# A change to a kernel

A Trainium2 kernel in raw Bass. Each change is traced through the code before it is run; then its result is given, and at the end why.

## The inputs

From the reference program:

~~~python
kernel_name = 'mk_seq_preln_d1_jaxref_r4_17151c'
_drawn_inputs = setup_inputs
def setup_inputs(seed: int=0):
    np.random.seed(seed)
    _w = jnp.asarray
    def _L0_attn_setup():
        import jax, jax.numpy as jnp
        import numpy as np
        DIM_MODEL = 512
        DQK = 64
        DV = 64
        NUM_HEADS = 32
        NUM_GROUPS = 8
        H_PER_G = NUM_HEADS // NUM_GROUPS
        ROPE_THETA = 10000.0
        RMS_EPS = 1e-06
        def _rope(x):
            d = x.shape[-1]
            s = x.shape[-2]
            inv_freq = 1.0 / ROPE_THETA ** (jnp.arange(0, d, 2, dtype=jnp.float32) / d)
            ang = jnp.arange(s, dtype=jnp.float32)[:, None] * inv_freq[None, :]
            cos, sin = (jnp.cos(ang), jnp.sin(ang))
            x1, x2 = (x[..., :d // 2], x[..., d // 2:])
            return jnp.concatenate([x1 * cos - x2 * sin, x2 * cos + x1 * sin], axis=-1)
        key = jax.random.key(seed)
        k1, k2, k3 = jax.random.split(key, 3)
        b, s = (2, 512)
        concat = NUM_HEADS * DQK + NUM_GROUPS * (DQK + DV)
        x = jax.random.normal(k1, (b, s, DIM_MODEL), dtype=jnp.float32)
        w_in = jax.random.normal(k2, (concat, DIM_MODEL), dtype=jnp.float32) * DIM_MODEL ** (-0.5)
        w_out = jax.random.normal(k3, (DIM_MODEL, NUM_HEADS * DV), dtype=jnp.float32) * (NUM_HEADS * DV) ** (-0.5)
        rms_w = jnp.ones((DIM_MODEL,), dtype=jnp.float32)
        return {'x': x, 'w_in': w_in, 'w_out': w_out, 'rms_w': rms_w}
    _L0_attn_in = _L0_attn_setup()
    def _L0_ffn_setup():
        import jax, jax.numpy as jnp
        import numpy as np
        D_MODEL = 512
        D_EXPERT = 2048
        EPS = 1e-08
        def ternary_quant(w):
            scale = jnp.mean(jnp.abs(w)) + EPS
            q = jnp.clip(jnp.round(w / scale), -1.0, 1.0) * scale
            return w + jax.lax.stop_gradient(q - w)
        key = jax.random.key(seed)
        k_x, k_up, k_gate, k_down = jax.random.split(key, 4)
        std_in = 1.0 / np.sqrt(D_MODEL)
        std_exp = 1.0 / np.sqrt(D_EXPERT)
        return {'x': jax.random.normal(k_x, (4, 512, D_MODEL), dtype=jnp.float32), 'W_up': jax.random.normal(k_up, (D_EXPERT, D_MODEL), dtype=jnp.float32) * std_in, 'W_gate': jax.random.normal(k_gate, (D_EXPERT, D_MODEL), dtype=jnp.float32) * std_in, 'W_down': jax.random.normal(k_down, (D_MODEL, D_EXPERT), dtype=jnp.float32) * std_exp}
    _L0_ffn_in = _L0_ffn_setup()
    _d = {'L0_attn_x': _L0_attn_in['x'], 'L0_attn_w_in': _L0_attn_in['w_in'], 'L0_attn_w_out': _L0_attn_in['w_out'], 'L0_attn_rms_w': _L0_attn_in['rms_w'], 'L0_ffn_W_up': _L0_ffn_in['W_up'], 'L0_ffn_W_gate': _L0_ffn_in['W_gate'], 'L0_ffn_W_down': _L0_ffn_in['W_down']}
    _x0 = _d['L0_attn_x']
    _d['L0_attn_x'] = jax.random.normal(jax.random.fold_in(jax.random.key(seed), 1), (1, 2048, 512), dtype=_x0.dtype)
    del _x0
    return _d
def setup_inputs(seed=0):
    import zlib
    import numpy as np
    out = dict(_drawn_inputs(seed))
    spreads = {'L0_attn_rms_w': (1.0, 0.6)}
    factors = {}
    for name, (base, spread) in spreads.items():
        noise = np.random.default_rng([zlib.crc32(name.encode()), seed]).standard_normal(out[name].shape)
        drawn = base * np.exp(spread * noise) if base else spread * noise
        out[name] = jnp.asarray(drawn.astype(out[name].dtype))
    for name, factor in factors.items():
        out[name] = (out[name] * factor).astype(out[name].dtype)
    return out
~~~

## The kernel

This version passes the check below. Parts that the changes do not touch are left out, as marked.

~~~python
import math
from contextlib import ExitStack
import numpy as np
import concourse.bass as bass
from concourse import mybir
F32 = mybir.dt.float32
F16 = mybir.dt.float16
BF16 = mybir.dt.bfloat16
ALU = mybir.AluOpType
ACT = mybir.ActivationFunctionType
AX = mybir.AxisListType
P = 128
S = 2048
D = 512
KT = D // P
TT = S // P
DH = 64
GROUPS = 8
HG = 4
ROPED = (HG + 1) * DH
GC = ROPED + DH
C = HG * GROUPS * DH
CT = C // P
CHUNK = 512
TPC = CHUNK // P
NCH = S // CHUNK
E = 2048
ET = E // P
# ... lines 29 to 41 left out
def normalise(nc, x, rms_w, resid_dram, yh, yl, ident, ahead):
    x_v = x[0].rearrange("(n p) d -> p n d", p=P)
    r_v = resid_dram.rearrange("(n p) d -> p n d", p=P)
    with ExitStack() as ctx:
# ... lines 46 to 60 left out
        pt = ctx.enter_context(nc.psum_tensor("n_pt", [P, TPC, KT, P], F32))
# ... lines 62 to 182 left out
        def _(pe):
            pe.wait_ge(ident_in, 16)
            for n in range(TT):
# ... lines 186 to 188 left out
                for k in range(KT):
                    last = nc.tensor.transpose(pt[:, n % TPC, k, :], y[:, n % TPC, k * P:(k + 1) * P], ident[:, :])
                last.then_inc(yt_ready, 1)
UNITS = NCH * HG
KEY_TILES = [TPC * (u // HG + 1) for u in range(UNITS)]
FIRST_STEP = [sum(KEY_TILES[:u]) for u in range(UNITS + 1)]
STEPS = FIRST_STEP[UNITS]
PIECES = STEPS
# ... lines 197 to 206 left out
HI_LAG = 5
QK_LOW_LAG = 6
TILES_KEPT = 4
HEAD = 3
POOL_STEPS = [i for i in range(STEPS) if i % 8 in (1, 3, 4, 6, 7)]
DVE_STEPS = [i for i in range(STEPS) if i not in POOL_STEPS]
DVE_HEAD, POOL_HEAD = (sum(i < HEAD for i in steps) for steps in (DVE_STEPS, POOL_STEPS))
def step_of(i):
    u = max(w for w in range(UNITS) if FIRST_STEP[w] <= i)
    return u, i - FIRST_STEP[u]
def first_query_tile(c, j):
    return max(0, j - TPC * c)
def score_bank(i):
    return i % SBANKS if i < STEPS - 1 else 1
def bank_before(i):
    return next(p for p in range(i - 1, i - 1 - 2 * SBANKS, -1) if score_bank(p % STEPS) == score_bank(i))
EXP_AHEAD = -min(bank_before(i) for i in range(SBANKS + 1))
def opening():
    idle = [(None, None, [])] * QK_LOW_LAG
    out = [(None, ("proj", 0, t), []) for t in range(TPC)] + idle
    out += [(None, ("proj", 0, TPC + i), [(0, 0, i)]) for i in range(KEY_TILES[0])]
    out += [(None, None, [(0, 1, i)]) for i in range(KEY_TILES[1])]
    return out
def slots():
    jobs = {}
    def place(slots, ahead, c):
        for t in range(TPC):
            jobs[slots[t * len(slots) // TPC]] = ("proj", ahead, TPC * c + t)
    first = FIRST_STEP
    place(range(first[2], first[5] - 2), 0, 2)
    place(range(first[6] + 4, first[9] - 1), 0, 3)
    place(range(first[10] + 2, first[13]), 1, 0)
    place(range(first[14], first[15] + 4), 1, 1)
    out = []
    for u in range(UNITS):
        n = KEY_TILES[u]
        ahead, w = divmod(u + 2, UNITS)
        m = KEY_TILES[w]
        for j in range(n):
            pieces = [(ahead, w, i) for i in range(m) if i * n // m == j]
# ... lines 247 to 262 stand in the diff
    last_proj = {}
    for n, (_, job, _) in enumerate(SLOTS):
        if job:
            last_proj[job[1], job[2] // TPC] = n
    timed = []
    for c in range(NCH):
        done = (FIRST_STEP[HG * (c + 1)] + LOW_OUT_LAG + 6) % STEPS
        behind = -int(c == NCH - 1)
        timed += [(done, ("turn", c, 0, behind)), (done + 4, ("store", c, 0, behind))]
    for (ahead, c), n in last_proj.items():
        for h in range(HG):
            before = UNITS * ahead + HG * (c - 2) + h
            free = FIRST_STEP[before + 1] + 1
            wanted = UNITS * ahead + HG * c + h - 2
            wanted = STEPS * (wanted // UNITS) + FIRST_STEP[wanted % UNITS]
            timed.append((max(n + QK_LOW_LAG + 2, free, wanted - 6), ("hh", c, h, ahead)))
        timed.append((n + QK_LOW_LAG + 4, ("k", c, 0, ahead)))
    for n, (_, _, pieces) in enumerate(SLOTS):
        for ahead, u, i in pieces:
            if i == KEY_TILES[u] - 1:
                timed.append((n + 2.5, ("lm", *divmod(u, HG), ahead)))
    wrapped = [(n - STEPS, (*item[:3], item[3] - 1)) if n >= STEPS else (n, item) for n, item in timed]
    return [item for _, item in sorted(wrapped, key=lambda e: e[0])]
TRANSFERS = transfers()
def slot(part, n):
    return part[n] if 0 <= n < len(part) else (None, None, [])
def attention(nc, w_in_t, w_out_t, attn_dram, yh, yl, ident, consts, cos, sin, wraw, raw):
    w_v = w_in_t.rearrange("g (k p) n -> p g k n", p=P)
    out_v = attn_dram.rearrange("x (c t) p (g a) q -> x g c p t (a q)", t=TPC, g=GROUPS)
    with ExitStack() as ctx:
        sb = lambda name, shape, dt: ctx.enter_context(nc.sbuf_tensor(name, shape, dt))
        sem = lambda name: ctx.enter_context(nc.semaphore(name))
        ident16, big, mask_kq, mask_qk = (consts[:, i, :] for i in range(4))
        wh = sb("wh", [P, KT, GC], F16)
        wl = sb("wl", [P, KT, GC], F16)
        rope_a = sb("rope_a", [P, TILES_KEPT, HG + 1, DH], F32)
        rope_b = sb("rope_b", [P, TILES_KEPT, HG + 1, DH], F32)
        qk_hi = sb("qk_hi", [P, 2, HG + 1, TPC, 2, DH], F16)
        qk_lo = sb("qk_lo", [P, 2, HG + 1, TPC, 2, DH], F16)
        k_hl = sb("k_hl", [P, 2, S], F16)
# ... lines 303 to 323 left out
        w_loaded = sem("w_loaded")
        w_high = sem("w_high")
        w_low = sem("w_low")
# ... lines 327 to 333 left out
        hh_in = [[sem(f"hh_in{b}{h}") for h in range(HG)] for b in range(2)]
        lm_in = [[sem(f"lm_in{b}{h}") for h in range(HG)] for b in range(2)]
        k_in = [sem(f"k_in{c}") for c in range(NCH)]
# ... lines 337 to 352 left out
        def wait_low(eng, g, i):
            if i in POOL_STEPS:
                eng.wait_ge(low_pool, g * len(POOL_STEPS) + POOL_STEPS.index(i) + 1)
            else:
                eng.wait_ge(low_dve, g * len(DVE_STEPS) + DVE_STEPS.index(i) + 1)
# ... lines 358 to 365 left out
        def _(sp):
            load_w = lambda g: sp.dma_start(wraw[:, :, :], w_v[:, g])\
                .then_inc(w_loaded, 16)
# ... lines 369 to 371 left out
            def query_high(g, c, h, ahead):
                gg = g + ahead
                sp.wait_ge(qk_high, gg * TT + TPC * (c + 1))
                if (before := UNITS * ahead + HG * (c - 2) + h) >= 0:
                    sp.wait_ge(exp_done, g * STEPS + FIRST_STEP[before + 1] + EXP_AHEAD)
                sp.dma_start_transpose(q_hh[:, c % 2, h, :].rearrange("p (t q) -> p t q", t=TPC),
                                       qk_hi[:, c % 2, h].rearrange("p t a d -> p (t a d)")).then_inc(hh_in[c % 2][h], 16)
            def query_low(g, c, h, ahead):
                gg = g + ahead
                sp.wait_ge(qk_low, gg * TT + TPC * (c + 1) + TILES_KEPT)
                sp.wait_ge(m_ready, gg * UNITS + HG * c + h + 1)
                if (before := UNITS * ahead + HG * (c - 2) + h) >= 0:
                    sp.wait_ge(exp_done, g * STEPS + FIRST_STEP[before + 1] + EXP_AHEAD)
                sp.dma_start_transpose(q_lm[:, c % 2, h, :].rearrange("p (t q) -> p t q", t=TPC),
                                       qk_lo[:, c % 2, h].rearrange("p t a d -> p (t a d)")).then_inc(lm_in[c % 2][h], 16)
            def keys(g, c, _, ahead):
                gg, side = g + ahead, (g + ahead) % 2
                sp.wait_ge(qk_high, gg * TT + TPC * (c + 1))
                sp.wait_ge(qk_low, gg * TT + TPC * (c + 1) + TILES_KEPT)
                for to, source in ((k_h1, qk_hi), (k_hl, qk_lo)):
                    sp.dma_start_transpose(to[:, side, c * CHUNK:(c + 1) * CHUNK].rearrange("p (t q) -> p t q", t=TPC),
                                           source[:, c % 2, HG].rearrange("p t a d -> p (t a d)")).then_inc(k_in[c], 16)
            def turn_out(g, c, _, behind):
                gg = g + behind
                if gg < 0:
                    return
                use = gg * NCH // 2 + c // 2
                sp.wait_ge(o_norm, gg * UNITS + HG * (c + 1) + 2)
                sp.wait_ge(o_stored[c % 2], 32 * use + 32)
                for x in range(2):
                    sp.dma_start_transpose(o_turn[:, c % 2, x].rearrange("p t (a q) -> p (t a) q", q=P),
                                           o_hl[:, c % 2, x].rearrange("p t h d -> p (t h d)")).then_inc(o_turned[c % 2], 16)
            def store(g, c, _, behind):
                gg = g + behind
                if gg < 0:
                    return
                use = gg * NCH // 2 + c // 2
                sp.wait_ge(o_turned[c % 2], 32 * use + 64)
                for x in range(2):
                    sp.dma_start(out_v[x, gg, c], o_turn[:, c % 2, x]).then_inc(o_stored[c % 2], 16)
            query_high(0, 0, 0, 0)
            keys(0, 0, 0, 0)
            query_high(0, 0, 1, 0)
            query_low(0, 0, 0, 0)
            for h in range(2, HG):
                query_high(0, 0, h, 0)
            query_low(0, 0, 1, 0)
            keys(0, 1, 0, 0)
            for h in range(HG):
# ... lines 421 to 443 stand in the diff
            def group(g, par, part):
                def side_read(kind, ahead, *arg):
                    if kind == "piece":
                        pe.wait_ge(maxs_used, (g + ahead) * PIECES + FIRST_STEP[arg[0]] + arg[1] + 1)
                    else:
                        pe.wait_ge(v_low, (g + ahead) * TT + arg[0] + 1)
                def take_bank(*item):
# ... lines 451 to 457 stand in the diff
                    if t == 0:
                        pe.wait_ge(w_low, (g + ahead + 1) * KT)
                    bank = take_bank("proj", ahead, t)
                    tok = slice(t * P, (t + 1) * P)
                    passes = [(yh, wh), (yh, wl), (yl, wh)]
                    for kt in range(KT):
                        for n, (a, b) in enumerate(passes):
                            last = nc.tensor.matmul(bank[:, 0:GC], a[:, kt, tok], b[:, kt, :],
                                                    start=(kt == 0 and n == 0), stop=(kt == KT - 1 and n == 2))
                    last.then_inc(misc_ready, 1)
                def max_piece(ahead, u, i):
                    c, h = divmod(u, HG)
                    t, kk = divmod(i, c + 1)
                    if i == 0:
                        pe.wait_ge(hh_in[c % 2][h], 16 * (2 * (g + ahead) + c // 2 + 1))
                        if h == 0:
                            pe.wait_ge(k_in[c], 32 * (g + ahead + 1))
                    bank = take_bank("piece", ahead, u, i)
                    width = CHUNK if kk < c else (t + 1) * P
                    last = nc.tensor.matmul(bank[:, 0:width], q_hh[:, c % 2, h, t * P:(t + 1) * P],
                                            k_hl[:, par ^ ahead, kk * CHUNK:kk * CHUNK + width], start=True, stop=(kk < c))
                    if kk == c:
                        last = nc.tensor.matmul(bank[:, width - P:width], big, mask_qk, start=False, stop=True)
                    last.then_inc(maxs_ready, 1)
                def scores(i, ahead=0):
                    gg, side = g + ahead, par ^ ahead
                    u, j = step_of(i)
                    c, h = divmod(u, HG)
                    if j == 0:
                        pe.wait_ge(lm_in[c % 2][h], 16 * (2 * gg + c // 2 + 1))
                    pe.wait_ge(exp_done, gg * STEPS + bank_before(i) + 1 + EXP_AHEAD)
                    r = first_query_tile(c, j)
                    diag = j >= TPC * c
                    keys = slice(j * P, (j + 1) * P)
                    out = sbank(i)[:, r * P:CHUNK]
                    nc.tensor.matmul(out, k_hl[:, side, keys], q_hh[:, c % 2, h, r * P:CHUNK], start=True, stop=False)
                    last = nc.tensor.matmul(out, k_h1[:, side, keys], q_lm[:, c % 2, h, r * P:CHUNK],
                                            start=False, stop=not diag)
                    if diag:
                        last = nc.tensor.matmul(sbank(i)[:, r * P:(r + 1) * P], big, mask_kq, start=False, stop=True)
                    last.then_inc(scores_ready, 1)
                def values(i):
                    u, j = step_of(i)
                    c = u // HG
                    if j == 0:
                        pe.wait_ge(o_out, g * UNITS + u + 1)
                    pe.wait_ge(exp_done, g * STEPS + i + 1 + EXP_AHEAD)
                    wait_low(pe, g, i)
                    for t in range(first_query_tile(c, j), TPC):
                        o = obank[:, t * VU:(t + 1) * VU]
                        weights = p_high[:, i % RING, t * P:(t + 1) * P]
                        nc.tensor.matmul(o, weights, v[:, par, j, 0:VU], start=(j == 0 and t == 0), stop=False,
                                         skip_group_check=True)
                        nc.tensor.matmul(o[:, 0:DH], weights, v[:, par, j, VL:VW], start=False, stop=False,
                                         skip_group_check=True)
                        last = nc.tensor.matmul(o, pl[:, i % RING, t * P:(t + 1) * P], v[:, par, j, 0:VU],
                                                start=False, stop=(j == TPC * c + t), skip_group_check=True)
                    last.then_inc(pv_done, 1)
                for step, job, pieces in part:
                    if step is not None and step >= HEAD:
                        scores(step)
                    for piece in pieces[:1]:
                        max_piece(*piece)
                    used = step - PV_LAG if step is not None else -1
                    starts_unit = used in FIRST_STEP
                    if used >= 0 and not starts_unit:
                        values(used)
                    if job:
                        project(*job[1:])
                    for piece in pieces[1:]:
# ... lines 528 to 545 stand in the diff
            def group(g, par, part):
                jobs_before = 0 if part is OPENING else len(OPENING_JOBS) + g * len(JOBS)
                def weights_high(ahead, kt):
                    if kt == 0:
                        act.wait_ge(w_loaded, (g + ahead + 1) * 16)
                    nc.scalar.activation(wh[:, kt, :], wraw[:, kt, :], ACT.Copy, scale=W_SCALE).then_inc(w_high, 1)
                def exps(i, ahead=0):
                    gg = g + ahead
                    u, j = step_of(i)
                    r = first_query_tile(u // HG, j)
                    act.wait_ge(scores_ready, gg * STEPS + i + 1)
                    if i >= RING or ahead:
                        act.wait_ge(pv_done, gg * STEPS + i - RING + 1)
                    nc.scalar.activation(p32[:, i % RING, r * P:CHUNK], sbank(i)[:, r * P:CHUNK], ACT.Exp,
                                         scale=SCALE).then_inc(exp_done, 1)
                def job_out(k, kind, ahead, *arg):
                    act.wait_ge(misc_ready, jobs_before + k + 1)
                    side = par ^ ahead
                    bank = side_bank(part, (kind, ahead, *arg))
                    t, = arg
                    nc.scalar.activation(v[:, side, t, 0:DH], bank[:, ROPED:GC], ACT.Copy,
                                         scale=1.0 / W_SCALE).then_inc(v_high, 1)
                def qk_high_part(ahead, t):
                    (c, tt), gg = divmod(t, TPC), g + ahead
                    act.wait_ge(roped_ready, gg * TT + t + 1)
                    if tt == 0 and (ahead or c >= 2):
                        for h in range(HG):
                            act.wait_ge(hh_in[c % 2][h], 16 * (2 * gg + c // 2))
                        act.wait_ge(k_in[(c - 2) % NCH], 32 * (gg + (c >= 2)))
                    turned = rope_a[:, t % TILES_KEPT]
                    nc.scalar.activation(qk_hi[:, c % 2, 0:HG, tt], turned[:, 0:HG].unsqueeze(2).broadcast_to([P, HG, 2, DH]),
                                         ACT.Copy)
                    nc.scalar.activation(qk_hi[:, c % 2, HG, tt, 0, :], turned[:, HG], ACT.Copy)
                    nc.scalar.activation(qk_lo[:, c % 2, HG, tt, 1, :], turned[:, HG], ACT.Copy).then_inc(qk_high, 1)
                def unit_high(u):
                    act.wait_ge(o_scaled, g * UNITS + u + 2)
                    wait_turned(act, g, u)
                    nc.scalar.activation(unit_part(0, u), onorm[:, u % 2], ACT.Copy).then_inc(o_high, 1)
                def unit_out(u):
                    act.wait_ge(pv_done, g * STEPS + FIRST_STEP[u + 1])
                    act.wait_ge(o_norm, g * UNITS + u + 1)
                    nc.scalar.activation(osb[:, u % 2].rearrange("p t w -> p (t w)"), obank, ACT.Copy).then_inc(o_out, 1)
                if part is OPENING:
                    for kt in range(KT):
                        weights_high(0, kt)
                k = 0
                for n in range(len(part) + 1):
                    step = slot(part, n)[0]
                    if job := slot(part, n - 1)[1]:
                        job_out(k, *job)
                        k += 1
                    if job := slot(part, n - HI_LAG)[1]:
                        qk_high_part(*job[1:])
# ... lines 599 to 620 stand in the diff
            nc.vector.memset(v[:, :, :, DH:DH + 1], 1.0).then_inc(ones_set, 1)
            for n, (s, ahead) in enumerate(((qk_low, TILES_KEPT), (exp_done, EXP_AHEAD),
                                             (o_out, 1), (o_norm, 1), (o_turned[0], 32), (o_turned[1], 32),
                                             (o_stored[0], 32), (o_stored[1], 32), (w_loaded, 16))):
                nc.vector.memset(credit[:, n:n + 1], 0.0).then_inc(s, ahead)
            nc.vector.memset(credit[:, 15:16], 0.0).then_inc(ones_set, 1)
            def group(g, par, part):
                def weights_low(ahead, kt):
                    dve.wait_ge(w_high, (g + ahead) * KT + kt + 1)
                    nc.vector.scalar_tensor_tensor(wl[:, kt, :], wraw[:, kt, :], W_SCALE, wh[:, kt, :], ALU.mult,
                                                   ALU.subtract).then_inc(w_low, 1)
                def low_part(i, ahead=0):
                    u, j = step_of(i)
                    r = first_query_tile(u // HG, j)
                    cols = slice(r * P, CHUNK)
                    dve.wait_ge(exp_done, (g + ahead) * STEPS + i + 1 + EXP_AHEAD)
                    nc.vector.tensor_tensor(pl[:, i % RING, cols], p32[:, i % RING, cols], p_high[:, i % RING, cols],
                                            ALU.subtract).then_inc(low_dve, 1)
                def reduce_piece(ahead, u, i):
                    gg, (c, h), n = g + ahead, divmod(u, HG), FIRST_STEP[u] + i
                    t, kk = divmod(i, c + 1)
                    width = CHUNK if kk < c else (t + 1) * P
                    dve.wait_ge(maxs_ready, gg * PIECES + n + 1)
                    nc.vector.reduce_max(mpart[:, u % 2, t, kk:kk + 1], side_bank(part, ("piece", ahead, u, i))[:, 0:width], AX.X)\
                        .then_inc(maxs_used, 1)
                    if i < KEY_TILES[u] - 1:
                        return
                    dve.wait_ge(maxs_used, gg * PIECES + n + 1)
                    if ahead or c >= 2:
                        dve.wait_ge(lm_in[c % 2][h], 16 * (2 * gg + c // 2))
                    nc.vector.reduce_max(qk_lo[:, c % 2, h, :, 1, 0:1].rearrange("p t a -> p (t a)"),
                                         mpart[:, u % 2, :, 0:c + 1], AX.X).then_inc(m_ready, 1)
                def out_of_bank(ahead, t):
                    gg, side, b = g + ahead, par ^ ahead, t % TILES_KEPT
                    bank = side_bank(part, ("proj", ahead, t))
                    halves = bank[:, 0:ROPED].rearrange("p (h a d) -> p h a d", h=HG + 1, a=2)
                    by_half = lambda a: a.rearrange("p (a d) -> p a d", a=2).unsqueeze(1).broadcast_to([P, HG + 1, 2, DH // 2])
                    roped = lambda a: a[:, b].rearrange("p h (a d) -> p h a d", a=2)
                    dve.wait_ge(v_high, gg * TT + t + 1)
                    dve.wait_ge(qk_low, gg * TT + t + 1)
                    nc.vector.tensor_tensor(roped(rope_a), halves, by_half(cos[:, t, :]), ALU.mult)
                    nc.vector.tensor_tensor(roped(rope_b), halves[:, :, ::-1, :], by_half(sin[:, t, :]), ALU.mult)\
                        .then_inc(rope_parts, 1)
                    nc.vector.scalar_tensor_tensor(v[:, side, t, VL:VW], bank[:, ROPED:GC], 1.0 / W_SCALE,
                                                   v[:, side, t, 0:DH], ALU.mult, ALU.subtract).then_inc(v_low, 1)
                def unit_reciprocal(u):
                    dve.wait_ge(o_out, g * UNITS + u + 1 + 1)
                    nc.vector.reciprocal(rden[:, u % 2, :].unsqueeze(2), osb[:, u % 2, :, DH:DH + 1])\
                        .then_inc(o_rden, 1)
                if part is OPENING:
                    for kt in range(KT):
                        weights_low(0, kt)
                for n in range(len(part) + LOW_LAG):
                    for piece in slot(part, n - 1)[2]:
# ... lines 675 to 681 stand in the diff
                    if job := slot(part, n - OUT_OF_BANK_LAG)[1]:
                        out_of_bank(*job[1:])
# ... lines 684 to 697 stand in the diff
            nc.gpsimd.memset(qk_lo[:, :, 0:HG, :, 1, :], 0.0).then_inc(rows_set, 1)
            nc.gpsimd.memset(qk_hi[:, :, HG, :, 1, 1:DH], 0.0).then_inc(rows_set, 1)
            nc.gpsimd.memset(qk_hi[:, :, HG, :, 1, 0:1], -1.0).then_inc(rows_set, 1)
            pool.wait_ge(ones_set, 2)
            def group(g, par, part):
                def low_part(i, ahead=0):
                    u, j = step_of(i)
                    r = first_query_tile(u // HG, j)
                    cols = slice(r * P, CHUNK)
                    pool.wait_ge(exp_done, (g + ahead) * STEPS + i + 1 + EXP_AHEAD)
                    nc.gpsimd.tensor_tensor(pl[:, i % RING, cols], p32[:, i % RING, cols], p_high[:, i % RING, cols],
                                            ALU.subtract).then_inc(low_pool, 1)
                def rope_sum(ahead, t):
                    b = t % TILES_KEPT
                    pool.wait_ge(rope_parts, (g + ahead) * TT + t + 1)
                    nc.gpsimd.tensor_tensor(rope_a[:, b], rope_a[:, b], rope_b[:, b], ALU.add).then_inc(roped_ready, 1)
                def qk_low_part(ahead, t):
                    (c, tt), gg = divmod(t, TPC), g + ahead
                    pool.wait_ge(qk_high, gg * TT + t + 1)
                    if tt == 0 and (ahead or c >= 2):
                        for h in range(HG):
                            pool.wait_ge(lm_in[c % 2][h], 16 * (2 * gg + c // 2))
                        pool.wait_ge(k_in[(c - 2) % NCH], 32 * (gg + (c >= 2)))
                    nc.gpsimd.tensor_tensor(qk_lo[:, c % 2, :, tt, 0, :], rope_a[:, t % TILES_KEPT], qk_hi[:, c % 2, :, tt, 0, :],
                                            ALU.subtract).then_inc(qk_low, 1)
                def unit_scale(u):
                    pool.wait_ge(o_out, g * UNITS + u + 1 + 1)
                    pool.wait_ge(o_rden, g * UNITS + u + 1)
                    nc.gpsimd.tensor_tensor(onorm[:, u % 2], osb[:, u % 2, :, 0:DH],
                                            rden[:, u % 2, :].unsqueeze(2).broadcast_to([P, TPC, DH]),
                                            ALU.mult).then_inc(o_scaled, 1)
                def unit_low(u):
                    pool.wait_ge(o_high, g * UNITS + u + 2)
                    wait_turned(pool, g, u)
                    nc.gpsimd.tensor_tensor(unit_part(1, u), onorm[:, u % 2], unit_part(0, u), ALU.subtract).then_inc(o_norm, 1)
                for n in range(len(part) + 2):
                    step = slot(part, n - 1)[0]
                    if step is not None:
                        if step in POOL_STEPS[POOL_HEAD:]:
                            low_part(step)
                        if step - OUT_LAG in FIRST_STEP[1:]:
                            unit_scale(FIRST_STEP.index(step - OUT_LAG) - 1)
                        if step - LOW_OUT_LAG in FIRST_STEP:
                            unit_low(FIRST_STEP.index(step - LOW_OUT_LAG) - 1)
                    if job := slot(part, n - SUM_LAG)[1]:
# ... lines 743 to 758 stand in the diff
    r_v = resid_dram.rearrange("(n p) d -> p n d", p=P)
    f_v = ffn_t.rearrange("m p n -> p m n")
    with ExitStack() as ctx:
        sb = lambda name, shape, dt: ctx.enter_context(nc.sbuf_tensor(name, shape, dt))
        sem = lambda name: ctx.enter_context(nc.semaphore(name))
        ones = sb("p_ones", [P, P], F32)
        mhalf = sb("p_mhalf", [P, 1], F32)
        wh = sb("p_wh", [P, CT, D], F16)
        wl = sb("p_wl", [P, CT, D], F16)
        att = sb("p_att", [P, 2, 2, CT, P], F16)
        stats = sb("p_stats", [P, 6], F32)
        mv = sb("p_mv", [P, 2], F32)
        veps = sb("p_veps", [P, 1], F32)
        rstd = sb("p_rstd", [P, 1], F32)
        ln = sb("p_ln", [P, D], F32)
        sums = sb("p_abs_sums", [P, 3, NQ], F32)
        total = sb("p_abs_total", [P, 3], F32)
        half = sb("p_half", [P, 3, 2], F32)
        below = sb("p_below", [P, 2, QN // 2], F16)
        credit = sb("p_credit", [P, 4], F32)
        ps = ctx.enter_context(nc.psum_tensor("p_ps", [P, 4, 512], F32))
        ybank = lambda b: ps[:, b, :]
        lbank = ps[:, 2, :]
        abank = ps[:, 3, :]
        by_tile = lambda bank: bank.rearrange("p (k n) -> p k n", k=4)
        raw_q = lambda q: raw[:, q * QN:(q + 1) * QN]
        halves = lambda r: slice(r * QN // 2, (r + 1) * QN // 2)
        raw_h = lambda r: raw[:, halves(r)]
        tern_h = lambda c, r: tern[:, bass.ds(c, 1), halves(r)].rearrange("p a n -> p (a n)")
        ones_set = sem("p_ones_set")
        half_set = sem("p_half_set")
        raw_in = [sem(f"p_raw_in{q}") for q in range(NQ)]
        raw_used = sem("p_raw_used")
        w_high = sem("p_w_high")
        z_in = sem("p_z_in")
        att_in = [sem(f"p_att_in{b}") for b in range(2)]
        y_ready = sem("p_y_ready")
        x2_ready = sem("p_x2_ready")
        stat = sem("p_stat")
        aggr = sem("p_aggr")
        var_ready = sem("p_var_ready")
# ... lines 800 to 811 left out
        def chunks(eng, steps):
            with eng.Fori(0, NCH - 2) as c:
# ... lines 814 to 848 left out
        def _(pe):
# ... lines 850 to 863 left out
            def steps(c, quantise, load_next, full):
                for t in range(TPC):
                    i = c * TPC + t
                    for q in range(NQ):
                        if t < TPC - 1:
                            project(c, t + 1, q)
                        elif full:
# ... lines 871 to 877 left out
                    for k in range(KT):
# ... lines 879 to 980 left out
def feed_forward(nc, tern, scale, x2, xh, xl, out):
    up = tern[:, 0, :].rearrange("p (k n) -> p k n", k=KT)
    gate = tern[:, 1, :].rearrange("p (k n) -> p k n", k=KT)
    down = tern[:, 2, :].rearrange("p (k n) -> p k n", k=ET)
    o_v = out[0].rearrange("(n p) d -> p n d", p=P)
    with ExitStack() as ctx:
# ... lines 987 to 992 left out
        hh = sb("f_hh", [P, ET, CHUNK], F16)
# ... lines 994 to 1010 left out
        def _(sp):
            with sp.Fori(0, TT) as i:
# ... lines 1013 to 1016 left out
        def _(pe):
            def product(bank, w, c, e):
                for k in range(KT):
                    for x in (xh, xl):
                        last = nc.tensor.matmul(bank, w[:, k, e * P:(e + 1) * P], x[:, k, bass.ds(c * CHUNK, CHUNK)],
                                                start=(k == 0 and x is xh), stop=(k == KT - 1 and x is xl))
# ... lines 1023 to 1028 left out
            def chunk(c, full):
# ... lines 1030 to 1034 left out
                for t in range(TPC):
                    pe.wait_ge(res_ready, c * TPC + t + 1)
                    for e in range(ET):
                        for h in (hh, hl):
                            last = nc.tensor.matmul(dbank(t), h[:, e, t * P:(t + 1) * P], down[:, e, :],
                                                    start=(e == 0 and h is hh), stop=(e == ET - 1 and h is hl))
                    last.then_inc(down_ready, 1)
            up_and_gate(0, 0)
            with pe.Fori(0, NCH - 1) as c:
# ... lines 1044 to 1046 left out
        def _(act):
            with act.Fori(0, NCH) as c:
# ... lines 1049 to 1055 left out
        def _(dve):
# ... lines 1057 to 1065 left out
            def high(c, e):
                dve.wait_ge(hid_ready, c * ET + e + 3)
                nc.vector.tensor_copy(hh[:, e, :], hid[:, e % 2, :]).then_inc(h_high, 1)
# ... lines 1069 to 1085 left out
            with dve.Fori(0, NCH - 1) as c:
# ... lines 1087 to 1089 left out
        def _(pool):
            with pool.Fori(0, NCH) as c:
                for e in range(ET):
                    pool.wait_ge(h_high, c * ET + e + 1)
                    nc.gpsimd.tensor_tensor(hl[:, e, :], hid[:, e % 2, :], hh[:, e, :], ALU.subtract).then_inc(h_low, 1)
def build(nc, x, w_in_t, w_out_t, rms_w, ffn_t, cos_dram, sin_dram, ident_dram, half_consts, out):
    resid = nc.dram_tensor("resid_scratch", (S, D), F32, kind="Internal").ap()
    attn = nc.dram_tensor("attn_scratch", (2, TT, P, CT, P), F16, kind="Internal").ap()
    with nc.sbuf_tensor("raw", [P, NW], F32) as raw, nc.sbuf_tensor("ident_sb", [P, P], F32) as ident:
        with ExitStack() as ctx:
            sb = lambda name, shape, dt: ctx.enter_context(nc.sbuf_tensor(name, shape, dt))
            yh = sb("yh", [P, KT, S], F16)
            yl = sb("yl", [P, KT, S], F16)
            consts = sb("consts", [P, 4, P], F16)
            cos = sb("cos_sb", [P, TT, DH], F32)
            sin = sb("sin_sb", [P, TT, DH], F32)
            wraw = sb("wraw", [P, KT, GC], F32)
            ahead = [(ident[:, :], ident_dram),
                     (wraw[:, :, :], w_in_t[0].rearrange("(k p) n -> p k n", p=P)),
                     (consts[:, :, :], half_consts),
                     (cos[:, :, :], cos_dram.rearrange("(n p) d -> p n d", p=P)),
                     (sin[:, :, :], sin_dram.rearrange("(n p) d -> p n d", p=P))]
            normalise(nc, x, rms_w, resid, yh, yl, ident, ahead)
            attention(nc, w_in_t, w_out_t, attn, yh, yl, ident, consts, cos, sin, wraw, raw[:, :])
        with ExitStack() as ctx:
            sb = lambda name, shape, dt: ctx.enter_context(nc.sbuf_tensor(name, shape, dt))
            tern = sb("tern", [P, 3, NW], F16)
            scale = sb("tern_scale", [P, 3], F32)
            x2 = sb("x2", [P, TT, D], F32)
            xh = sb("xh", [P, KT, S], F16)
            xl = sb("xl", [P, KT, S], F16)
            output_projection(nc, raw, ffn_t, ident, attn, resid, tern, scale, x2, xh, xl)
            feed_forward(nc, tern, scale, x2, xh, xl, out)
def shape_constants():
    inv_freq = (np.float32(1.0) / np.float32(10000.0) ** (np.arange(0, DH, 2, dtype=np.float32) / np.float32(DH)))
    ang = np.arange(S, dtype=np.float32)[:, None] * inv_freq.astype(np.float32)[None, :]
    cos, sin = np.cos(ang).astype(np.float32), np.sin(ang).astype(np.float32)
    big = np.float16(30000.0)
    key, query = np.arange(P)[:, None], np.arange(P)[None, :]
    half = np.stack([np.eye(P), np.eye(P) * big, np.where(key > query, -big, 0), np.where(query > key, -big, 0)], axis=1)
    unit = np.float32(QK_SCALE / W_SCALE)
    return (np.concatenate([cos, cos], 1) * unit, np.concatenate([-sin, sin], 1) * unit, np.eye(P, dtype=np.float32),
            half.astype(np.float16))
def kernel(L0_attn_x, L0_attn_w_in, L0_attn_w_out, L0_attn_rms_w, L0_ffn_W_up, L0_ffn_W_gate, L0_ffn_W_down):
    import concourse.bacc as bacc
    from concourse.bass_utils import run_bass_kernel_spmd
    w = np.asarray(L0_attn_w_in)
# ... lines 1137 to 1143 stand in the diff
    arrays = {
        "x": np.asarray(L0_attn_x), "w_in_t": by_group.transpose(0, 2, 1), "w_out_t": np.asarray(L0_attn_w_out).T,
        "rms_w": np.asarray(L0_attn_rms_w), "ffn_t": ffn_t, "cos": cos, "sin": sin, "ident": ident, "half_consts": half,
    }
    arrays = {n: np.ascontiguousarray(a) for n, a in arrays.items()}
    nc = bacc.Bacc("TRN2", target_bir_lowering=False, num_devices=1)
    args = [nc.dram_tensor(n, a.shape, mybir.dt.from_np(a.dtype), kind="ExternalInput").ap() for n, a in arrays.items()]
    out = nc.dram_tensor("out", (1, S, D), F32, kind="ExternalOutput").ap()
    build(nc, *args, out)
    return run_bass_kernel_spmd(nc, [arrays], core_ids=[0]).results[0]["out"]
~~~

## The check

Each version is built for the chip and then run in the instruction-level simulator with its race detector on. The run must end, and the outputs must be finite and agree with the reference within bounds. A version can fail by a data race, a semaphore race, a deadlock, NaN or inf, wrong values, a read of memory that it has not written, or a refusal by the build. The simulator fills memory that was never written with NaN and refuses most reads of bytes that still belong to an earlier tile.

## Change 1, to the kernel above

~~~diff
--- before.py
+++ after.py
@@ -247,16 +247,22 @@
             out.append((FIRST_STEP[u] + j, jobs.get(FIRST_STEP[u] + j), pieces))
     return out
 OPENING = opening()
+SLOTS = slots()
+FINAL = [(step, job if job and not job[1] else None, [piece for piece in pieces if not piece[0]])
+         for step, job, pieces in SLOTS]
 LAST = []
-SLOTS = slots()
 JOBS = [job for _, job, _ in SLOTS if job]
 def side_work(part):
     return [item for _, job, pieces in part
             for item in [("piece", *p) for p in pieces[:1]] + ([job] if job else []) + [("piece", *p) for p in pieces[1:]]]
 OPENING_SIDE = side_work(OPENING)
 SLOTS_SIDE = side_work(SLOTS)
+FINAL_SIDE = side_work(FINAL)
 def side_of(part):
-    return OPENING_SIDE if part is OPENING else SLOTS_SIDE
+    return OPENING_SIDE if part is OPENING else SLOTS_SIDE if part is SLOTS else FINAL_SIDE
+def every_group(group):
+    for g in range(GROUPS):
+        group(g, g % 2, SLOTS if g < GROUPS - 1 else FINAL)
 OPENING_JOBS = [job for _, job, _ in OPENING if job]
 W_SPLIT = {FIRST_STEP[9] + 3 * kt: kt for kt in range(KT)}
 def transfers():
@@ -421,23 +427,27 @@
                 if ("hh", 1, h, 1) in TRANSFERS:
                     query_high(0, 1, h, 0)
             for g in range(GROUPS):
-                sp.wait_ge(w_low, (g + 1) * KT)
-                load_w(g + 1)
+                final = g == GROUPS - 1
+                if not final:
+                    sp.wait_ge(w_low, (g + 1) * KT)
+                    load_w(g + 1)
                 sp.wait_ge(exp_done, g * STEPS + EXP_AHEAD)
                 for kind, c, *arg in TRANSFERS:
+                    if final and arg[1] == 1:
+                        continue
                     {"turn": turn_out, "store": store, "hh": query_high, "lm": query_low, "k": keys}[kind](g, c, *arg)
             turn_out(GROUPS, NCH - 1, 0, -1)
             store(GROUPS, NCH - 1, 0, -1)
-            sp.wait_ge(w_loaded, 16 * (GROUPS + 1))
+            sp.wait_ge(w_loaded, 16 * GROUPS + 16)
             sp.wait_ge(w_out_in, 16)
             for s in o_stored:
                 sp.wait_ge(s, 32 * NCH // 2 * GROUPS + 32)
             for c in range(2):
                 for h in range(HG):
-                    sp.wait_ge(hh_in[c][h], 16 * 2 * GROUPS + (16 if ("hh", c, h, 1) in TRANSFERS else 0))
-                    sp.wait_ge(lm_in[c][h], 16 * 2 * GROUPS + (16 if ("lm", c, h, 1) in TRANSFERS else 0))
+                    sp.wait_ge(hh_in[c][h], 16 * 2 * GROUPS)
+                    sp.wait_ge(lm_in[c][h], 16 * 2 * GROUPS)
             for c in range(NCH):
-                sp.wait_ge(k_in[c], 32 * GROUPS + (32 if c < 2 else 0))
+                sp.wait_ge(k_in[c], 32 * GROUPS)
         @block.tensor
         def _(pe):
             pe.wait_ge(ones_set, 2)
@@ -451,7 +461,7 @@
                     r = side_of(part).index(item)
                     if r >= SIDE:
                         side_read(*side_of(part)[r - SIDE])
-                    elif part is SLOTS:
+                    elif part is not OPENING:
                         side_read("piece", 0, 1, KEY_TILES[1] - 1)
                     return side_bank(part, item)
                 def project(ahead, t):
@@ -528,18 +538,16 @@
                         max_piece(*piece)
                     if starts_unit:
                         values(used)
-                if part is SLOTS:
+                if part is not OPENING:
                     for i in range(STEPS - PV_LAG, STEPS):
-                        if i >= STEPS - HEAD:
+                        if i >= STEPS - HEAD and part is SLOTS:
                             scores(i - (STEPS - HEAD), ahead=1)
                         values(i)
                 else:
                     for i in range(HEAD):
                         scores(i)
             group(0, 0, OPENING)
-            with pe.Fori(0, GROUPS // 2) as pair:
-                for par in range(2):
-                    group(pair * 2 + par, par, SLOTS)
+            every_group(group)
         @block.scalar
         def _(act):
             act.wait_ge(ones_set, 2)
@@ -599,22 +607,20 @@
                     if step is not None:
                         if step >= HEAD:
                             exps(step)
-                        if step in W_SPLIT:
+                        if step in W_SPLIT and part is SLOTS:
                             weights_high(1, W_SPLIT[step])
                     if step is not None and step - OUT_LAG in FIRST_STEP[1:]:
                         unit_out(FIRST_STEP.index(step - OUT_LAG) - 1)
                     if step is not None and step - HIGH_LAG in FIRST_STEP:
                         unit_high(FIRST_STEP.index(step - HIGH_LAG) - 1)
-                for i in range(HEAD if part is not LAST else 0):
+                for i in range(HEAD if part in (OPENING, SLOTS) else 0):
                     exps(i, ahead=int(part is SLOTS))
-                if part is SLOTS:
+                if part in (SLOTS, FINAL):
                     unit_out(UNITS - 1)
                 if part is LAST:
                     unit_high(-1)
             group(0, 0, OPENING)
-            with act.Fori(0, GROUPS // 2) as pair:
-                for par in range(2):
-                    group(pair * 2 + par, par, SLOTS)
+            every_group(group)
             group(GROUPS, 0, LAST)
         @block.vector
         def _(dve):
@@ -675,7 +681,7 @@
                         reduce_piece(*piece)
                     step = slot(part, n - 1)[0]
                     if step is not None:
-                        if step in W_SPLIT:
+                        if step in W_SPLIT and part is SLOTS:
                             weights_low(1, W_SPLIT[step])
                     if slot(part, n - LOW_LAG)[0] in DVE_STEPS[DVE_HEAD:]:
                         low_part(slot(part, n - LOW_LAG)[0])
@@ -684,14 +690,12 @@
                     step = slot(part, n - 2)[0]
                     if step is not None and step - OUT_LAG in FIRST_STEP[1:]:
                         unit_reciprocal(FIRST_STEP.index(step - OUT_LAG) - 1)
-                for i in DVE_STEPS[:DVE_HEAD]:
+                for i in DVE_STEPS[:DVE_HEAD if part in (OPENING, SLOTS) else 0]:
                     low_part(i, ahead=int(part is SLOTS))
-                if part is SLOTS:
+                if part in (SLOTS, FINAL):
                     unit_reciprocal(UNITS - 1)
             group(0, 0, OPENING)
-            with dve.Fori(0, GROUPS // 2) as pair:
-                for par in range(2):
-                    group(pair * 2 + par, par, SLOTS)
+            every_group(group)
         @block.gpsimd
         def _(pool):
             nc.gpsimd.memset(onorm[:, 1], 0.0).then_inc(o_scaled, 1)
@@ -743,16 +747,14 @@
                         rope_sum(*job[1:])
                     if job := slot(part, n - QK_LOW_LAG)[1]:
                         qk_low_part(*job[1:])
-                for i in POOL_STEPS[:POOL_HEAD if part is not LAST else 0]:
+                for i in POOL_STEPS[:POOL_HEAD if part in (OPENING, SLOTS) else 0]:
                     low_part(i, ahead=int(part is SLOTS))
-                if part is SLOTS:
+                if part in (SLOTS, FINAL):
                     unit_scale(UNITS - 1)
                 if part is LAST:
                     unit_low(-1)
             group(0, 0, OPENING)
-            with pool.Fori(0, GROUPS // 2) as pair:
-                for par in range(2):
-                    group(pair * 2 + par, par, SLOTS)
+            every_group(group)
             group(GROUPS, 0, LAST)
 def output_projection(nc, raw, ffn_t, ident, attn_dram, resid_dram, tern, scale, x2, xh, xl):
     a_v = attn_dram.rearrange("x n p k q -> p x n k q")
@@ -1137,7 +1139,6 @@
     nq, nk = C, GROUPS * DH
     by_group = np.concatenate([w[:nq].reshape(GROUPS, HG * DH, D), w[nq:nq + nk].reshape(GROUPS, DH, D),
                                w[nq + nk:].reshape(GROUPS, DH, D)], axis=1)
-    by_group = np.concatenate([by_group, by_group[:1]])
     ffn_t = np.stack([np.asarray(m).T.reshape(-1, P, m.shape[0]).transpose(1, 0, 2).reshape(P, -1)
                       for m in (L0_ffn_W_up, L0_ffn_W_gate, L0_ffn_W_down)])
     cos, sin, ident, half = shape_constants()
~~~

### Trace

1. The diff, hunk by hunk.
- Tables: `SLOTS` moves up. `FINAL` is `SLOTS` without jobs or pieces whose ahead is 1. New: `FINAL_SIDE`, a three-way `side_of`, and `every_group`, a Python loop over 8 groups.
- SP: the last group skips `load_w` and every transfer with `arg[1] == 1`. The closing waits on `w_loaded`, `hh_in`, `lm_in` and `k_in` are rewritten.
- PE: `take_bank` tests `part is not OPENING`. The tail runs ahead scores only for `SLOTS`. The `Fori` goes.
- ACT: `weights_high(1, ...)` only in `SLOTS`, head exps in `OPENING` and `SLOTS`, `unit_out` also in `FINAL`.
- DVE: the same for `weights_low`, `low_part` and `unit_reciprocal`.
- Pool: the same for `low_part` and `unit_scale`.
- Host: `by_group` loses its ninth, wrapped group.

2. Tables. `SLOTS` is made before `JOBS`, `side_work` and `transfers()` use it. In `FINAL`, `job[1]` is the ahead field of `("proj", ahead, t)`, and `piece[0]` is the ahead field of `(ahead, u, i)`. Both filters name the right field. `LAST` is a separate empty list, so the identity tests tell the four parts apart.

3. Host array. `load_w(g)` reads `w_v[:, g]`. `w_in_t` now has groups 0 to 7. The SP loop loads `g + 1` for g = 0 to 6, so the largest index is 7. Group 0 comes from `w_in_t[0]` in `ahead` of `build`. No index 8 remains, so the access stays in bounds.

4. `w_loaded`, counted by hand. The increments printed are two. First, the credit loop lists `(w_loaded, 16)` and does `nc.vector.memset(credit[:, n:n + 1], 0.0).then_inc(s, ahead)`, which gives 16 and stands for group 0, whose DMA belongs to `normalise`. Second, each `load_w` adds 16.
- Before the change: 16 + 8 × 16 = 144, and the closing wait was `16 * (GROUPS + 1)` = 144. They agree.
- After it: g = 0 adds 16 (32), g = 3 brings it to 80, g = 6 to 128. At g = 7, `final` is true and no load is issued. The total is 16 + 7 × 16 = 128.
- The new wait is `sp.wait_ge(w_loaded, 16 * GROUPS + 16)`, that is 144, the old number spelled otherwise.
128 never reaches 144.

5. Could some left-out line supply the missing 16? Lines 369 to 371 of the SP block are not printed. The users of the count bound it: `weights_high(0, 0)` in the opening waits for `(0 + 0 + 1) * 16` = 16, met by the credit alone. `weights_high(1, 0)` at g = 0 waits for 32, which has to mean that `load_w(1)` landed. A further load before the loop would let that 32 be met without `load_w(1)`, and the old closing wait of 144 would then not cover the eighth load. The printed arithmetic fits exactly one credit and one increment per loop load. The skill's DMA page says only the full 16 means that all data landed, so no partial or additional counts come from a DMA with an increment of 16. `w_loaded` is passed to no other printed function.

6. The neighbouring closing waits, for comparison. `hh_in[c][h]`: buffer c serves chunks c and c + 2, two transfers per group. Over 8 groups that is 16 × 16 = 256 = `16 * 2 * GROUPS`. Transfers for group 8 are dropped, and the wait dropped its additional 16. `lm_in` is the same. `k_in[c]`: two transfers of 16 per group, 256 in all, equal to `32 * GROUPS`. These three were lowered with their producers. `w_loaded` alone was not.

7. Does the skip of `arg[1] == 1` drop a transfer that group 7 needs? Tuples are `(kind, c, h, ahead)`, so `arg` is `(h, ahead)` and `arg[1]` is the ahead. Items wrapped past `STEPS` have their ahead lowered, so group 7's wrapped ones appear as ahead 0 in its own pass and still run. Items of ahead 1 at g = 7 belong to group 8 only. The turns carry 0 or -1. Nothing needed is lost.

8. PE side banks in `FINAL`. The PE, ACT and DVE all receive `part = FINAL`, and `side_of(FINAL)` gives `FINAL_SIDE`, so the lookups by index agree among them. The body of `side_bank` is not printed. For r < `SIDE`, `side_read("piece", 0, 1, KEY_TILES[1] - 1)` waits on unit 1 of group 7, whose pieces were made ahead in group 6 and are read by the DVE there. That is met. For r >= `SIDE` the item `SIDE` earlier in `FINAL_SIDE` is awaited, and it is in the list.

9. Job counts. `jobs_before` at g = 7 is `len(OPENING_JOBS) + 7 * len(JOBS)`, and all seven earlier groups ran the full `JOBS`. `FINAL` keeps the ahead-0 jobs in the same order, so `misc_ready` waits count k from 0 properly.

10. Head steps. Steps 0 to 2 of group 7 have their scores, exps and lows done in the tail of group 6, since `part is SLOTS` there. `FINAL` starts scores at `HEAD` and issues no head for group 8. `exp_done` ends at 8 × `STEPS` + `EXP_AHEAD`, enough for `values(STEPS - 1)`. `low_dve` and `low_pool` end at whole groups, as `wait_low` needs. No wait is left on a removed increment here.

11. Output tail. `turn_out(GROUPS, 3, 0, -1)` has gg = 7 and waits for `o_norm` of 112 + 16 + 2 = 130. The credit gives 1, eight groups give 16 each (units -1 to 14), and `LAST` gives 1: 130. `unit_scale(15)` and `unit_out(15)` run in `FINAL`, so `LAST` has its operands. This closes by the count.

12. Weight splits. `weights_high(1, ...)` and `weights_low(1, ...)` are both gated by `part is SLOTS`. `w_low` ends at 8 × `KT`: the opening gives 4, and groups 0 to 6 give 28. The largest SP wait is at g = 6, `(6 + 1) * KT` = 28, and the largest PE wait asks 32 for group 7. Both are reached.

13. Weighing. Index ranges, head work, side banks and output counts hold. One wait does not: SP asks `w_loaded` for 144, and the printed increments stop at 128, on every schedule. SP stands there for ever after the last store, so the block cannot end and `output_projection` is never reached. No ordering fault was seen to come before it. The forecast is a hang at that closing wait, found when all engines stop.

Verdict before the run: it deadlocks (chance of passing: 3 in 100).

### Result

The version deadlocked.

~~~text
DeadlockException: Deadlock detected!
simulate(): machine quiescent with 5 timeline(s) still parked — deadlock:
  The program has branches, so an instruction said to be still to come may never run.
  Core 0: SP is stuck at I-1661 (EventSemaphore, just after kernel.py:417): w_loaded (Sem129) is 128 and must be >= 144. Everything found on this core that adds to it has run; DVE I-32227 (Memset, kernel.py:631) is the last in program order.
  Core 0: PL is stuck at I-40000 (EventSemaphore, just after kernel.py:736): barrier_Pool_Activation_PE_DVE_SP_gather (Sem96) is 3 and must be >= 4. SP I-39997 (Drain, just before kernel.py:823) would add 1, but comes 13 instructions after I-1661, where SP is stuck; 8 more instructions would add to it.
  Core 0: DVE is stuck at I-39996 (EventSemaphore, just before kernel.py:904): barrier_Pool_Activation_PE_DVE_SP_release (Sem97) is 0 and must be >= 1. PL I-40001 (EventSemaphore) would add 4, but comes 1 instruction after I-40000, where PL is stuck; 2 more instructions would add to it.
  Core 0: PE is stuck at I-39994 (EventSemaphore, just before kernel.py:858): barrier_Pool_Activation_PE_DVE_SP_release (Sem97) is 0 and must be >= 1. PL I-40001 (EventSemaphore) would add 4, but comes 1 instruction after I-40000, where PL is stuck; 2 more instructions would add to it.
  Core 0: ACT is stuck at I-39992 (EventSemaphore, just before kernel.py:887): barrier_Pool_Activation_PE_DVE_SP_release (Sem97) is 0 and must be >= 1. PL I-40001 (EventSemaphore) would add 4, but comes 1 instruction after I-40000, where PL is stuck; 2 more instructions would add to it.
~~~

## Trying a fix

Step 4 of the trace already found this fault: SP's I-1661 is the closing wait on `w_loaded`, with 128 present and 144 required, and the DVE Memset at kernel.py:631 is the credit. The wait must drop the 16 of the removed ninth load.

~~~diff
--- before.py
+++ after.py
@@ -439,5 +439,5 @@
             turn_out(GROUPS, NCH - 1, 0, -1)
             store(GROUPS, NCH - 1, 0, -1)
-            sp.wait_ge(w_loaded, 16 * GROUPS + 16)
+            sp.wait_ge(w_loaded, 16 * GROUPS)
             sp.wait_ge(w_out_in, 16)
             for s in o_stored:
~~~

The wait now asks 128, exactly the credit plus seven loads, so SP passes it and still covers every load. The closing waits behind it also balance: `o_stored` reaches 32 + 16 × 32 = 544, and `hh_in`, `lm_in` and `k_in` each reach 256. The other engines already stood at the barrier, so attention had run. The remaining risk is a fault in the phases after the barrier, which the change leaves alone, or a wrong value only now compared. Chance of passing: 93 in 100.

The patched version passed the check.

The run confirms that the wait for 144 on `w_loaded` was the only fault this check found; the patched version was not run on a chip. The patch cures the fault: the wait still covers the credit and all seven loads. It gives up no part of the change. The printed code shows no other closing wait to mend.

## Why change 1 failed

The deciding rule, that a wait must not ask for more than its increments supply, follows from the code's arithmetic and is confirmed by the run. Before the change an eighth load, of the wrapped group, met the same number. A chip would hang too: the Trainium skill's page on debugging hangs names an unsatisfiable semaphore wait as a usual cause.

The trace in hindsight. Steps 4 and 13 decided it. One clause of step 5 is false: a DMA does pass through partial counts on its way to 16, and only its finished total is exactly 16, which is all that the recount needs. Step 5 also argued around the unprinted SP lines before the loop; the message settles that doubt, since its final value leaves no room for a further load.

To carry over. When a change drops an increment, recount every wait that counted it as credit plus remaining increments, the closing waits included; a wait respelled in the diff (`16 * GROUPS + 16` for `16 * (GROUPS + 1)`) may hold the same number as before.
